# A change to a kernel

A Trainium2 kernel in raw Bass. Each change is traced through the code before it is run; then its result is given, and at the end why.

## The inputs

From the reference program:

~~~python
kernel_name = 'mk_prb_d2_jaxref_r8_cc28c2'
~~~

The reference program's inputs, by name, type and shape:

~~~text
L0_attn_x: float32 [4, 256, 256]
L0_attn_in_proj_w: float32 [1160, 256]
L0_attn_conv_w: float32 [640, 4]
L0_attn_conv_b: float32 [640]
L0_attn_dt_bias: float32 [8]
L0_attn_A_log: float32 [8]
L0_attn_D: float32 [8]
L0_attn_norm_w: float32 [512]
L0_attn_out_proj_w: float32 [256, 512]
L0_ffn_ln1_w: float32 [256]
L0_ffn_wq: float32 [256, 2048]
L0_ffn_wk: float32 [256, 512]
L0_ffn_wv: float32 [256, 512]
L0_ffn_wo: float32 [2048, 256]
L0_ffn_ln2_w: float32 [256]
L0_ffn_gate_w: float32 [256, 8]
L0_ffn_w1: float32 [8, 256, 1024]
L0_ffn_w2: float32 [8, 1024, 256]
L0_ffn_w3: float32 [8, 256, 1024]
L1_attn_in_proj_w: float32 [256, 1344]
L1_attn_conv_w: float32 [768, 4]
L1_attn_conv_b: float32 [768]
L1_attn_A_log: float32 [64]
L1_attn_D: float32 [64]
L1_attn_dt_bias: float32 [64]
L1_attn_norm_w: float32 [512]
L1_attn_out_proj_w: float32 [512, 256]
L1_ffn_gate_w: float32 [16, 256]
L1_ffn_w_gate: float32 [16, 176, 256]
L1_ffn_w_up: float32 [16, 176, 256]
L1_ffn_w_down: float32 [16, 256, 176]
~~~

## The kernel

This version passes the check below. Parts that the changes do not touch are left out, as marked.

~~~python
from contextlib import ExitStack
import numpy as np
import concourse.bass as bass
from concourse import mybir
from concourse.alu_op_type import AluOpType as ALU
F32 = mybir.dt.float32
F32R = mybir.dt.float32r
BF16 = mybir.dt.bfloat16
ACT = mybir.ActivationFunctionType
X = mybir.AxisListType.X
P = 128
B, S, H = 4, 256, 256
T = B * S
KH = H // P
HALF = 512
NHALF = T // HALF
# ... lines 17 to 33 left out
SMALL = [("ident", P), ("mask", P), ("eps", 2), ("ln1_w", KH), ("ln2_w", KH), ("gw0", KH * X0), ("gw1", KH * X1),
         ("lower0", X0 * X0), ("lower1", X1 * X1), ("conv0_b", 6), ("dt0", 2), ("d0", NE0), ("conv1_b", 6), ("dt1", 2),
         ("d1", NE1), ("norm0_w", NE0), ("norm1_w", NE1), ("delta1", Q1)]
def half(hf):
    return slice(hf * HALF, (hf + 1) * HALF)
# ... lines 39 to 43 left out
def wait_after(eng, sem, n):
    if not (isinstance(n, int) and n <= 0):
        eng.wait_ge(sem, n)
# ... lines 47 to 50 left out
def norm_phase(nc, new, name, src, dst, ones, ident, eps, centred, weight=None, hi=None, lo=None, ahead=()):
# ... lines 52 to 55 left out
    with ExitStack() as ctx:
        sb, sem = new(ctx)
        xc = sb("xc", [P, n, T]) if centred else src
        sq = sb("sq", [P, n, T])
# ... lines 60 to 65 left out
        paired, squares_paired, sums, centre, squared, sq_sums, stds, rstds, diagonals, spread, normed, his, los = (
            sem(s) for s in ("paired", "squares_paired", "sums", "centre", "squared", "sq_sums", "stds", "rstds", "diagonals", "spread", "normed", "his", "los"))
        ahead_loaded, ahead_his = [sem(f"ahead_loaded{i}") for i in range(len(ahead))], [sem(f"ahead_his{i}") for i in range(len(ahead))]
        nc.scalar.preload_act_table(ACT.Sqrt)
        block = ctx.enter_context(nc.Block())
        @block.sync
        def _(sp):
            for i, w in enumerate(ahead):
                load_and_split(nc, w, sp=sp, loaded=ahead_loaded[i])
        @block.tensor
        def _(pe):
            if centred:
                for hf in range(NHALF):
                    pe.wait_ge(paired, hf + 1)
                    nc.tensor.matmul(ps_mean[:, hf], ones, pair[:, half(hf)], start=True, stop=True).then_inc(sums, 1)
            for hf in range(NHALF):
                pe.wait_ge(squares_paired, hf + 1)
                for t in range(NT):
                    tok = slice((hf * NT + t) * P, (hf * NT + t + 1) * P)
                    mm = nc.tensor.matmul(ps_sq[:, hf, t:t + 1], sq[:, 0, tok], ones[:, 0:1], start=True, stop=True)
                mm.then_inc(sq_sums, 1)
            for hf in range(NHALF):
                pe.wait_ge(diagonals, hf + 1)
                nc.tensor.matmul(ps_r[:, hf], ones, diagonal[:, hf * NT:(hf + 1) * NT].rearrange("p t c -> p (t c)"),
                                 start=True, stop=True).then_inc(spread, 1)
        @block.scalar
        def _(act):
            for hf in range(NHALF):
                if centred:
                    act.wait_ge(centre, hf + 1)
                nc.scalar.activation(sq[:, :, half(hf)], xc[:, :, half(hf)], ACT.Square).then_inc(squared, 1)
            for i, w in enumerate(ahead):
                load_and_split(nc, w, act=act, loaded=ahead_loaded[i], his=ahead_his[i])
            for hf in range(NHALF):
                act.wait_ge(sq_sums, hf + 1)
                nc.scalar.activation(std[:, hf * NT:(hf + 1) * NT], ps_sq[:, hf, 0:NT], ACT.Sqrt, bias=eps, scale=1.0 / width).then_inc(stds, 1)
            if hi is not None:
                for hf in range(NHALF):
                    act.wait_ge(normed, hf + 1)
                    nc.scalar.activation(hi[:, :, half(hf)], dst[:, :, half(hf)], ACT.Copy).then_inc(his, 1)
        def split_lo(engine, eng, hf):
            eng.wait_ge(his, hf + 1)
            engine.tensor_tensor(lo[:, :, half(hf)], dst[:, :, half(hf)], hi[:, :, half(hf)].bitcast(F32), ALU.subtract).then_inc(los, 1)
        @block.gpsimd
        def _(pool):
            for i, w in enumerate(ahead):
                load_and_split(nc, w, pool=pool, his=ahead_his[i])
            if hi is not None:
                split_lo(nc.gpsimd, pool, 0)
        @block.vector
        def _(dve):
            def pair_squares(hf):
                dve.wait_ge(squared, hf + 1)
                nc.vector.tensor_tensor(sq[:, 0, half(hf)], sq[:, 0, half(hf)], sq[:, 1, half(hf)], ALU.add).then_inc(squares_paired, 1)
            if centred:
                for hf in range(NHALF):
                    nc.vector.tensor_tensor(pair[:, half(hf)], src[:, 0, half(hf)], src[:, 1, half(hf)], ALU.add).then_inc(paired, 1)
# ... lines 123 to 130 left out
            for hf in range(NHALF):
# ... lines 132 to 135 left out
                nc.vector.tensor_tensor(diagonal[:, part], ident.unsqueeze(1).to_broadcast([P, NT, P]),
                                        rstd[:, part].unsqueeze(2).to_broadcast([P, NT, P]), ALU.mult).then_inc(diagonals, 1)
            if centred:
                dve.wait_ge(centre, NHALF)
            for hf in range(NHALF):
                dve.wait_ge(spread, hf + 1)
# ... lines 142 to 151 left out
def load_and_split(nc, w, sp=None, act=None, pool=None, loaded=None, his=None):
    w_dram, raw, hi, lo = w
    if sp:
        sp.dma_start(raw, w_dram.rearrange("(k p) n -> p k n", p=P)).then_inc(loaded, 16)
# ... lines 156 to 161 left out
def mixer_project(nc, new, name, w_hi, w_lo, cw_dram, xn_hi, xn_lo, conv_outs, gate_s, dt, cp, dt_rows, tiles, mup, dcol, bias_col,
# ... lines 163 to 165 left out
    with ExitStack() as ctx:
        sb, sem = new(ctx)
# ... lines 168 to 176 left out
        (loaded, cw_ready, projected, conv_took, gate_took, dt_took, pads, taps, silued, magnitude, exped, summed, logged, rest,
         corrected, dt_ready, a_capped, a_exp, a_ready, exponents, decays, cleared, copied, zeroed, cps, sent) = (sem(s) for s in (
# ... lines 179 to 181 left out
        block = ctx.enter_context(nc.Block())
# ... lines 183 to 193 left out
        def _(sp):
            sp.dma_start(cw[:], cw_dram).then_inc(loaded, 16)
            sp.wait_ge(zeroed, 1)
            sp.dma_start(da_dram.rearrange("c h l -> h c l"), by_chunk(decay)).then_inc(sent, 16)
            if router:
                router.sp(sp)
            sp.wait_ge(sent, 16)
        @block.gpsimd
        def _(pool):
            nc.gpsimd.memset(padded[:, :, :, 0:KCONV - 1], 0.0).then_inc(pads, 1)
            pool.wait_ge(rest, 1)
            pool.wait_ge(logged, 1)
            nc.gpsimd.tensor_tensor(dt_l, dt_l, dt_u, ALU.subtract).then_inc(corrected, 1)
            pool.wait_ge(dt_ready, 1)
            nc.gpsimd.memset(starts, 0.0).then_inc(cleared, 1)
            pool.wait_ge(cleared, 1)
            pool.wait_ge(decays, 1)
            nc.gpsimd.tensor_copy(by_chunk(starts)[:, :, 0:1], by_chunk(decay)[:, :, 0:1]).then_inc(copied, 1)
            pool.wait_ge(copied, 1)
            nc.gpsimd.memset(by_chunk(decay)[:, :, 0:1], 0.0).then_inc(zeroed, 1)
            if router:
                pool.wait_ge(zeroed, 1)
                router.pool(pool)
        @block.tensor
        def _(pe):
            for n, (kind, c0, m, i, hf) in enumerate(blocks):
                f = slice(c0, c0 + m)
                if router and n == 4:
                    router.pe_1(pe)
                if n >= BANKS:
                    for semaphore, count in readers(n - BANKS):
                        pe.wait_ge(semaphore, count)
                for k in range(KH):
                    mm = product3(nc, ps[0:m, n % BANKS], w_hi[:, k, f], w_lo[:, k, f],
                                  xn_hi[:, k, half(hf)], xn_lo[:, k, half(hf)], k == 0, k == KH - 1)
                mm.then_inc(projected, 1)
            if router:
                router.pe_2(pe)
        @block.scalar
        def _(act):
            def take_conv(j):
                i = convs[j]
                mc = conv_outs[i].shape[0]
                for hf in range(NHALF):
# ... lines 238 to 250 left out
            def gates(i):
                for hf in range(NHALF):
                    n = block_of("gate", i, hf)
                    act.wait_ge(projected, n)
                    nc.scalar.activation(gate_s[:, i, half(hf)], ps[:, (n - 1) % BANKS], ACT.Silu, scale=mup[0]).then_inc(gate_took, 1)
# ... lines 256 to 285 left out
        def _(dve):
            done = [0]
            def convolve(j):
# ... lines 289 to 291 left out
                for k in range(KCONV - 1):
                    if k:
                        dve.wait_ge(taps, done[0])
                    nc.vector.scalar_tensor_tensor(out=acc[0:mc, j % 2], in0=padded[0:mc, i, :, k:k + S], scalar=cw[0:mc, i, k:k + 1],
                                                   in1=acc[0:mc, j % 2], op0=ALU.mult, op1=ALU.add).then_inc(taps, 1)
# ... lines 297 to 300 left out
            for hf in range(NHALF):
                n = block_of("conv" if dt_alone is None else "dt", dt_tile, hf)
                dve.wait_ge(projected, n)
                src = ps[DT, (n - 1) % BANKS]
                dst = dt_x[:, half(hf)] if dt_alone is None else dt_alone(dt_x, hf)
                src = src if dt_alone is None else src.rearrange("p (b c l) -> p b c l", b=2, l=Q)
                nc.vector.tensor_scalar(dst, src, dcol[DT, 0:1], None, ALU.add).then_inc(dt_took, 1)
            dve.wait_ge(dt_took, NHALF)
# ... lines 309 to 312 left out
            nc.vector.tensor_scalar(dt_u, dt_e, 1.0, None, ALU.add).then_inc(summed, 1)
            convolve(1)
            dve.wait_ge(logged, 1)
            nc.vector.scalar_tensor_tensor(out=dt_u, in0=dt_u, scalar=-1.0, in1=dt_e, op0=ALU.add, op1=ALU.subtract).then_inc(rest, 1)
# ... lines 317 to 322 left out
            nc.vector.scalar_tensor_tensor(out=dt, in0=dt_x, scalar=0.0, in1=dt_l, op0=ALU.max, op1=ALU.add).then_inc(dt_ready, 1)
# ... lines 324 to 331 left out
            nc.vector.tensor_tensor_scan(cp, decay, starts, 0.0, ALU.mult, ALU.add).then_inc(cps, 1)
# ... lines 333 to 335 left out
def turn_phase(nc, new, name, conv_x, bt, dt, cp, DT, x_tok, b_tok, dt_tok, cp_tok, ident, addends=None):
    n, nh = bt.shape[0], DT.stop - DT.start
    with ExitStack() as ctx:
        sb, sem = new(ctx)
        ps_x = ctx.enter_context(nc.psum_tensor(name + "_ps_x", [P, 2, HALF], F32))
        ps_b = ctx.enter_context(nc.psum_tensor(name + "_ps_b", [P, 2, HALF], F32))
        x_turned, b_turned, x_copied, b_copied = (sem(s) for s in ("x_turned", "b_turned", "x_copied", "b_copied"))
        block = ctx.enter_context(nc.Block())
        @block.gpsimd
        def _(pool):
            if addends:
                a, b = addends
                nc.gpsimd.tensor_tensor(a[:], a[:], b[:], ALU.add)
        @block.tensor
        def _(pe):
            for t in range(TT):
                tok = slice(t * P, (t + 1) * P)
                if t >= 2:
                    wait_after(pe, x_copied, t - 1)
                for c in range(len(conv_x)):
                    mm = nc.tensor.transpose(ps_x[:, t % 2, c * P:(c + 1) * P], conv_x[c][:, tok], ident)
                mm.then_inc(x_turned, 1)
                if t >= 2:
                    wait_after(pe, b_copied, t - 1)
                o = ps_b[:, t % 2]
                nc.tensor.transpose(o[:, 0:n], bt[:, tok], ident[0:n, 0:n])
                nc.tensor.transpose(o[:, n:n + nh], dt[:, tok], ident[DT, DT])
                nc.tensor.transpose(o[:, n + nh:n + 2 * nh], cp[:, tok], ident[DT, DT]).then_inc(b_turned, 1)
        @block.scalar
        def _(act):
            for t in range(TT):
                act.wait_ge(x_turned, t + 1)
                nc.scalar.activation(x_tok[:, t, :], ps_x[:, t % 2], ACT.Copy).then_inc(x_copied, 1)
        @block.vector
        def _(dve):
            for t in range(TT):
                dve.wait_ge(b_turned, t + 1)
                o = ps_b[:, t % 2]
                nc.vector.tensor_copy(b_tok[:, t, :], o[:, 0:n])
                nc.vector.tensor_copy(dt_tok[:, t, :], o[:, n:n + nh])
                nc.vector.tensor_copy(cp_tok[:, t, :], o[:, n + nh:n + 2 * nh]).then_inc(b_copied, 1)
class Scan0:
    def __init__(self, nc, ctx, new, conv_x, bt, ct, x_tok, b_tok, dt_tok, cp_tok, da_dram, d_col, y_t, ident):
        sb, sem = new(ctx)
        self.nc, self.conv_x, self.bt, self.ct, self.x_tok, self.b_tok, self.dt_tok, self.cp_tok = nc, conv_x, bt, ct, x_tok, b_tok, dt_tok, cp_tok
        self.da_dram, self.d_col, self.y_t, self.ident = da_dram, d_col, y_t, ident
# ... lines 382 to 388 left out
        (self.delta_made, self.ld_da, self.staged, self.g_made, self.scanned, self.m_made, self.xd_made, self.xdec_made, self.y_made,
         self.s_made, self.s_kept, self.o_made, self.o_scaled, self.y_kept, self.turned, self.y_out) = (sem(s) for s in (
# ... lines 391 to 416 left out
    def pe_step(self, pe, b, c, t, s):
# ... lines 418 to 436 left out
        if (t, s) == (2, 0):
# ... lines 438 to 442 left out
            for i in range(NE0):
                mm = nc.tensor.transpose(self.ps[:, 1, i * P:(i + 1) * P], self.y_tok[:, i * P:(i + 1) * P], self.ident)
            mm.then_inc(self.turned, 1)
    def dve_start(self, dve):
        self.nc.vector.tensor_copy(self.delta[:].rearrange("p (h l) -> p h l", l=Q0),
                                   self.ident.unsqueeze(1).to_broadcast([P, NH0, Q0])).then_inc(self.delta_made, 1)
        dve.wait_ge(self.delta_made, 1)
    def dve_step(self, dve, b, c, t, s):
        nc, q = self.nc, 2 * b + c
        if (t, s) == (0, 0):
            dve.wait_ge(self.ld_da, 16 * (q + 1))
            wait_after(dve, self.y_made, q)
            nc.vector.tensor_tensor_scan(self.m[:].rearrange("p h l -> p (h l)"), self.da[:], self.delta[:], 0.0,
                                         ALU.mult, ALU.add).then_inc(self.scanned, 1)
# ... lines 457 to 477 left out
        if (t, s) == (1, 2) and c == 1:
            dve.wait_ge(self.o_scaled, b + 1)
            dve.wait_ge(self.y_made, q + 1)
            nc.vector.tensor_tensor(self.y_tok[:], self.ps[:, 0], self.through[:], ALU.add).then_inc(self.y_kept, 1)
        if (t, s) == (2, 1):
            dve.wait_ge(self.turned, q + 1)
            tok = bass.ds(q * Q0, Q0)
            for i in range(NE0):
                op = nc.vector.scalar_tensor_tensor(out=self.y_t[:, i, tok], in0=self.conv_x[i][:, tok], scalar=self.d_col[:, i:i + 1],
                                                    in1=self.ps[:, 1, i * P:(i + 1) * P], op0=ALU.mult, op1=ALU.add)
            op.then_inc(self.y_out, 1)
class Router:
    def __init__(self, nc, ctx, new, name, h_t, gw, lower, w_dram, ident, X_, TOP, renorm, memory=None):
        sb, sem = new(ctx)
        self.nc, self.h_t, self.gw, self.lower, self.w_dram, self.ident, self.X_, self.TOP, self.renorm = nc, h_t, gw, lower, w_dram, ident, X_, TOP, renorm
        self.d, self.e, self.w, self.rank = (sb(s, [P, TT, X_]) for s in ("d", "e", "w", "rank"))
        self.mx, self.den, self.rden = sb("mx", [P, TT]), sb("den", [P, TT]), sb("rden", [P, TT])
        memory = sb("pairs", [P, 2, TT * X_ * X_])[:] if memory is None else memory
# ... lines 496 to 498 left out
        self.logits, self.shifted, self.exped, self.weighed, self.turned, self.copied, self.sent, self.chain, self.shared, self.equal, self.before, self.greater, self.counted = (
            sem(s) for s in ("logits", "shifted", "exped", "weighed", "turned", "copied", "sent", "chain", "shared", "equal",
# ... lines 501 to 509 left out
    def pe_2(self, pe):
        pe.wait_ge(self.weighed, 1)
        for t in range(TT):
            mm = self.nc.tensor.transpose(self.ps[0:self.X_, 1 - t // 4, (t % 4) * P:(t % 4 + 1) * P], self.w[:, t, :], self.ident)
# ... lines 514 to 517 left out
    def act_2(self, act):
        act.wait_ge(self.turned, 1)
        for hf in range(NHALF):
            op = self.nc.scalar.activation(self.w_t[:, half(hf)], self.ps[0:self.X_, 1 - hf], ACT.Copy)
        op.then_inc(self.copied, 1)
    def sp(self, sp):
        sp.wait_ge(self.copied, 1)
        sp.dma_start(self.w_dram, self.w_t[:]).then_inc(self.sent, 16)
# ... lines 526 to 549 left out
    def pool(self, pool):
# ... lines 551 to 555 left out
        nc.gpsimd.tensor_tensor(self.gt, self.gt, self.eq, ALU.add).then_inc(self.counted, 1)
    def dve_3(self, dve):
        nc, X_, e, w = self.nc, self.X_, self.e, self.w
        wide = [P, TT, X_]
        dve.wait_ge(self.counted, 1)
        self.link(dve, nc.vector.reduce_sum(self.rank[:], self.gt, axis=X))
        op = nc.vector.scalar_tensor_tensor(out=w[:], in0=self.rank[:], scalar=self.TOP - 0.5, in1=e[:], op0=ALU.is_lt, op1=ALU.mult)
        if self.renorm:
            self.link(dve, op)
            self.link(dve, nc.vector.reduce_sum(self.den[:], w[:], axis=X))
# ... lines 566 to 572 stand in the diff
        sb, sem = new(ctx)
        w_raw = sb("w_raw", [P, n, H])
        w_hi, w_lo = sb("w_hi", [P, n, H], F32R), sb("w_lo", [P, n, H], F32R)
        g = sb("g", [P, n, T])
        g_hi, g_lo = sb("g_hi", [P, n, T], F32R), sb("g_lo", [P, n, T], F32R)
        std, rstd, diagonal = sb("std", [P, TT]), sb("rstd", [P, TT]), sb("diagonal", [P, TT, P])
        factor = sb("factor", [P, T])
        ps = ctx.enter_context(nc.psum_tensor(name + "_ps", [P, KH, NHALF, HALF], F32))
# ... lines 581 to 594 stand in the diff
                act.wait_ge(gated, hf * n + k + 1)
                nc.scalar.activation(g_hi[:, k, half(hf)], g[:, k, half(hf)], ACT.Copy).then_inc(g_his, 1)
            for hf in range(NHALF):
                for k in range(n):
                    high(hf, k)
                    if hf == 0 and k == 1:
                        act.wait_ge(loaded, 16)
                        for i in range(n):
                            op = nc.scalar.activation(w_hi[:, i], w_raw[:, i], ACT.Copy, scale=norm_w[:, i:i + 1])
                        op.then_inc(w_his, 1)
                nc.scalar.activation(sq[:, :, half(hf)], (g if gate_first else y_t)[:, :, half(hf)], ACT.Square).then_inc(squared, 1)
            for hf in range(NHALF):
                act.wait_ge(sq_sums, hf + 1)
                nc.scalar.activation(std[:, hf * NT:(hf + 1) * NT], ps_sq[:, hf, 0:NT], ACT.Sqrt, bias=eps, scale=1.0 / (n * P)).then_inc(stds, 1)
                act.wait_ge(spread, hf + 1)
                nc.scalar.activation(factor[:, half(hf)], ps_r[:, hf], ACT.Copy).then_inc(factors, 1)
        @block.gpsimd
        def _(pool):
            for hf in range(NHALF):
                pool.wait_ge(squared, hf + 1)
                nc.gpsimd.tensor_tensor(sq[:, 0:n // 2, half(hf)], sq[:, 0:n // 2, half(hf)], sq[:, n // 2:, half(hf)],
                                        ALU.add).then_inc(paired, 1)
# ... lines 617 to 623 stand in the diff
                pe.wait_ge(paired, hf + 1)
                for t in range(NT):
                    tok = slice((hf * NT + t) * P, (hf * NT + t + 1) * P)
                    for k in range(n // 2):
                        mm = nc.tensor.matmul(ps_sq[:, hf, t:t + 1], sq[:, k, tok], ones[:, 0:1], start=k == 0, stop=k == n // 2 - 1)
                mm.then_inc(sq_sums, 1)
            def spread_factor(hf):
                pe.wait_ge(diagonals, hf + 1)
                nc.tensor.matmul(ps_r[:, hf], ones, diagonal[:, hf * NT:(hf + 1) * NT].rearrange("p t c -> p (t c)"),
                                 start=True, stop=True).then_inc(spread, 1)
            def product(hf, k):
                pe.wait_ge(g_los, hf * n + k + 1)
                for d in range(KH):
                    f = slice(d * P, (d + 1) * P)
                    mm = product3(nc, ps[:, d, hf], w_hi[:, k, f], w_lo[:, k, f], g_hi[:, k, half(hf)], g_lo[:, k, half(hf)],
                                  k == 0, k == n - 1)
                    if k == n - 1:
                        mm.then_inc(made, 1)
# ... lines 642 to 653 left out
        def _(dve):
            def gate(hf, k):
                nc.vector.tensor_tensor(g[:, k, half(hf)], y_t[:, k, half(hf)], gate_s[:, k, half(hf)], ALU.mult).then_inc(gated, 1)
            def low(hf, k):
                dve.wait_ge(g_his, hf * n + k + 1)
                nc.vector.tensor_tensor(g_lo[:, k, half(hf)], g[:, k, half(hf)], g_hi[:, k, half(hf)].bitcast(F32), ALU.subtract).then_inc(g_los, 1)
            def invert(hf):
# ... lines 661 to 664 left out
                nc.vector.tensor_tensor(diagonal[:, part], ident.unsqueeze(1).to_broadcast([P, NT, P]),
                                        rstd[:, part].unsqueeze(2).to_broadcast([P, NT, P]), ALU.mult).then_inc(diagonals, 1)
# ... lines 667 to 671 left out
            for k in range(n):
                op = nc.vector.scalar_tensor_tensor(out=w_lo[:, k], in0=w_raw[:, k], scalar=norm_w[:, k:k + 1], in1=w_hi[:, k].bitcast(F32),
# ... lines 674 to 676 left out
            low(0, 3)
            for k in range(n):
                gate(1, k)
                if k > 0:
                    low(1, k - 1)
            low(1, n - 1)
            for hf in range(NHALF):
                invert(hf)
                dve.wait_ge(factors, hf + 1)
                for d in range(KH):
# ... lines 687 to 693 stand in the diff
        (_, _, wk_hi, wk_lo), (_, _, wv_hi, wv_lo) = wk, wv
        ps = ctx.enter_context(nc.psum_tensor("kv_ps", [P, 8, HALF], F32))
        made, low_took, high_took, v_took, zeroed = (
            sem(s) for s in ("made", "low_took", "high_took", "v_took", "zeroed"))
        block = ctx.enter_context(nc.Block())
        nk = KT * NHALF
        @block.gpsimd
        def _(pool):
            nc.gpsimd.memset(kz[D:P, 0], 0.0)
            nc.gpsimd.memset(kz[0:D, 1], 0.0).then_inc(zeroed, 1)
        @block.tensor
        def _(pe):
            for n in range(nk + TT):
                if n >= 8:
                    wait_after(pe, low_took, n - 7)
                    wait_after(pe, high_took, n - 7)
                for k in range(KH):
                    if n < nk:
                        f = slice(n // 2 * P, (n // 2 + 1) * P)
                        mm = product3(nc, ps[:, n % 8], wk_hi[:, k, f], wk_lo[:, k, f],
                                      hn_hi[:, k, half(n % 2)], hn_lo[:, k, half(n % 2)], k == 0, k == KH - 1)
                    else:
                        tok = slice((n - nk) * P, (n - nk + 1) * P)
                        mm = product3(nc, ps[:, n % 8], hn_hi[:, k, tok], hn_lo[:, k, tok],
                                      wv_hi[:, k], wv_lo[:, k], k == 0, k == KH - 1)
                mm.then_inc(made, 1)
        @block.scalar
        def _(act):
            for n in range(nk):
                act.wait_ge(made, n + 1)
                nc.scalar.activation(kz[0:D, 0, n // 2, half(n % 2)], ps[0:D, n % 8], ACT.Copy).then_inc(low_took, 1)
            for t in range(0, TT, 2):
                act.wait_ge(made, nk + t + 1)
                nc.scalar.activation(v_tok[:, t, :], ps[:, (nk + t) % 8], ACT.Copy).then_inc(v_took, 1)
        @block.vector
        def _(dve):
            for n in range(nk):
                dve.wait_ge(made, n + 1)
                nc.vector.tensor_copy(kz[D:P, 1, n // 2, half(n % 2)], ps[D:P, n % 8]).then_inc(high_took, 1)
            for t in range(1, TT, 2):
                dve.wait_ge(made, nk + t + 1)
                nc.vector.tensor_copy(v_tok[:, t, :], ps[:, (nk + t) % 8])
def attention_phase(nc, new, io, hn_hi, hn_lo, kz, v_tok, xn, h_t, ident, ident_bf, mask_bf):
# ... lines 737 to 740 left out
    with ExitStack() as ctx:
        sb, sem = new(ctx)
# ... lines 743 to 758 left out
        ld_q, ld_o = [sem("ld_q0"), sem("ld_q1")], [sem("ld_o0"), sem("ld_o1")]
        (wq_his, wq_los, wo_his, wo_los, q_made, q_taken, v_staged, s_made, maxed, nb_made, exp_made, inverted, p_made,
         ta_made, tb_made, pta_copied, ptb_copied, o_made, o_his, o_los, wo_made, wo_taken, copied) = (
            sem(s) for s in ("wq_his", "wq_los", "wo_his", "wo_los", "q_made", "q_taken", "v_staged", "s_made", "maxed",
# ... lines 763 to 765 left out
        block = ctx.enter_context(nc.Block())
# ... lines 767 to 777 left out
        def _(sp):
            def load(m, i):
                j, slot = NI * m + i, i % 2
                wait_after(sp, wq_los, j - 1)
                sp.dma_start(wq_raw[:, slot], io["wq_tiles"][bass.ds(j, 1)].rearrange("a p k n -> p (a k) n")).then_inc(ld_q[slot], 16)
                wait_after(sp, wo_los, j - 1)
                sp.dma_start(wo_raw[:, slot], io["wo_tiles"][bass.ds(j, 1)].rearrange("a p n -> p (a n)")).then_inc(ld_o[slot], 16)
            for i in range(NI):
                load(0, i)
            with sp.Fori(1, KT) as m:
                for i in range(NI):
                    load(m, i)
# ... lines 790 to 814 left out
        def _(pe):
            def project_q(m, i, hf):
# ... lines 817 to 821 left out
                for k in range(KH):
                    mm = product3(nc, ps_a[:], wq_hi[:, i % 2, k], wq_lo[:, i % 2, k],
                                  hn_hi[:, k, half(hf)], hn_lo[:, k, half(hf)], k == 0, k == KH - 1)
                mm.then_inc(q_made, 1)
            def project_o(m, i, hf, d, queries):
# ... lines 827 to 835 left out
                product3(nc, ps_a[:], wo_hi[:, i % 2, f], wo_lo[:, i % 2, f],
                         o_hi[:, i % 2, half(hf)], o_lo[:, i % 2, half(hf)], True, True).then_inc(wo_made, 1)
# ... lines 838 to 851 left out
            def turn(m, i, b):
# ... lines 853 to 856 left out
                for h in range(2):
                    nc.tensor.transpose(ps_t[:, 0, 2 * h * P:(2 * h + 1) * P], p[:, (4 + h) * P:(5 + h) * P], ident)
                    mm = nc.tensor.transpose(ps_t[:, 0, (2 * h + 1) * P:(2 * h + 2) * P], p[:, 2 * h * P:(2 * h + 1) * P], ident)
                mm.then_inc(ta_made, 1)
                wait_after(pe, ptb_copied, u)
                for h in range(2):
                    mm = nc.tensor.transpose(ps_t[:, 1, h * P:(h + 1) * P], p[:, (2 * h + 1) * P:(2 * h + 2) * P], ident)
# ... lines 864 to 876 left out
            for hf in range(NHALF):
# ... lines 878 to 903 left out
        def _(act):
# ... lines 905 to 914 left out
            def take_q(m, i, hf):
                j = NI * m + i
                act.wait_ge(q_made, 2 * j + hf + 1)
                nc.scalar.activation(q[:, i % 2, half(hf)], ps_a[:], ACT.Copy).then_inc(q_taken, 1)
# ... lines 919 to 937 left out
            for hf in range(NHALF):
# ... lines 939 to 958 left out
        def _(dve):
# ... lines 960 to 984 left out
            def take_projection(m, i, hf, d):
                dve.wait_ge(wo_made, 4 * (NI * m + i) + 2 * hf + d + 1)
                nc.vector.tensor_tensor(h_t[:, d, half(hf)], ps_a[:], h_t[:, d, half(hf)], ALU.add).then_inc(wo_taken, 1)
# ... lines 988 to 1016 left out
class Experts:
    def __init__(self, nc, ctx, new, name, w_dram, func, t_hi, t_lo, acc):
        sb, sem = new(ctx)
        self.nc, self.w_dram, self.func, self.t_hi, self.t_lo, self.acc = nc, w_dram, func, t_hi, t_lo, acc
# ... lines 1021 to 1028 left out
        self.ld_ab, self.ld_c = [sem("ld_ab0"), sem("ld_ab1")], [sem("ld_c0"), sem("ld_c1")]
        (self.ab_his, self.ab_los, self.c_his, self.c_los, self.u_made, self.r_made, self.rc_made, self.g_made, self.g_his,
         self.g_los, self.y_made, self.y_added) = (
            sem(s) for s in ("ab_his", "ab_los", "c_his", "c_los", "u_made", "r_made", "rc_made", "g_made", "g_his", "g_los",
# ... lines 1033 to 1040 left out
        nc, (hf, j), n = self.nc, divmod(s, 2), 4 * t + s
# ... lines 1042 to 1051 left out
        nc, (hf, j), n = self.nc, divmod(s, 2), 4 * t + s
# ... lines 1053 to 1100 left out
        (hf, j), n = divmod(s, 2), 4 * t + s
# ... lines 1102 to 1133 left out
def experts0_and_scan0_phase(nc, new, io, t_hi, t_lo, cw_dram, x_t, scan_operands):
    NT = FT0 // 2
    NX = X0 // B
    with ExitStack() as ctx:
        sb, sem = new(ctx)
# ... lines 1139 to 1141 left out
        ld_router = [sem("ld_router0"), sem("ld_router1")]
        block = ctx.enter_context(nc.Block())
# ... lines 1144 to 1149 left out
        def _(sp):
            for t in range(NX * NT):
                for j in range(2):
                    x.load(sp, t, j)
            with sp.Fori(1, B) as b:
                for t in range(NX * NT):
                    for j in range(2):
                        x.load(sp, NX * NT * b + t, j)
        @block.tensor
        def _(pe):
            for b, first, last in turns(pe, B):
                for c, t, s in steps():
                    turn = NT * (NX * b + c) + t
                    x.up(pe, turn, s)
                    scan.pe_step(pe, b, c, t, s)
                    x.down_behind(pe, turn, s, first and c == 0 and t == 0)
            x.pe_end(pe, NT * X0 - 1)
        @block.scalar
        def _(act):
            def load_router(e, slot):
                act.dma_start(router[:, slot], cw_dram[bass.ds(e, 1)].partition_broadcast(P)).then_inc(ld_router[slot], 16)
            load_router(0, 0)
            scan.act_start(act)
            x.act_start(act)
            load_router(1, 1)
            for b, first, last in turns(act, B):
                for c, t, s in steps():
                    e = NX * b + c
                    x.activate(act, NT * e + t, s, last and c == NX - 1 and t == NT - 1)
                    x.split_g_hi(act, NT * e + t, s)
                    scan.act_step(act, b, c, t, s, last)
                    if t == NT - 1 and s == 3 and not last:
                        act.wait_ge(x.rc_made, 4 * NT * (e + 1))
                        load_router(e + NX, c)
        @block.gpsimd
        def _(pool):
            for b, first, last in turns(pool, B):
                for c, t, s in steps():
                    if t == 0 and s == 0:
                        pool.wait_ge(ld_router[c], 16 * (b + 1))
                    x.pool_step(pool, NT * (NX * b + c) + t, s, router[:, c, half(s // 2)])
                    scan.pool_step(pool, b, c, t, s)
        @block.vector
        def _(dve):
            scan.dve_start(dve)
            for b, first, last in turns(dve, B):
                for c, t, s in steps():
                    turn = NT * (NX * b + c) + t
                    x.dve_prepare(dve, turn, s, first and c == 0 and t == 0, last and c == NX - 1 and t == NT - 1)
                    x.gate(dve, turn, s)
                    x.split_g(dve, turn, s)
                    scan.dve_step(dve, b, c, t, s)
            x.dve_end(dve, NT * X0 - 1)
# ... lines 1203 to 1218 left out
def experts1_and_scan1_phase(nc, new, io, t_hi, t_lo, cw_dram, x_t, router, scan_operands):
    NT = FT1 // 2
    with ExitStack() as ctx:
        sb, sem = new(ctx)
        x = Experts(nc, ctx, new, "x1", io["x1_w"], ACT.Silu, t_hi, t_lo, x_t)
        scan = Scan1(nc, ctx, new, *scan_operands)
        ld_router = [sem("ld_router0"), sem("ld_router1")]
        nc.scalar.preload_act_table(ACT.Silu)
        block = ctx.enter_context(nc.Block())
        @block.sync
        def _(sp):
            for t in range(NT):
                for j in range(2):
                    x.load(sp, t, j)
                    if t > 0:
                        sp.wait_ge(x.rc_made, 4 * (t - 1) + 3 + j)
                    for e, a, z in router_segments(2 * t + j):
                        sp.dma_start(router[a:z, j], cw_dram[e:e + 1].partition_broadcast(z - a)).then_inc(ld_router[j], 16)
                if t == 0:
                    scan.load_first_tot(sp)
        @block.tensor
        def _(pe):
            for t, first, last, chunk, more in turns_beside_chunks(pe, NT, NC1):
                for s in range(4):
                    x.up(pe, t, s)
                    if chunk:
                        scan.pe_place(pe, t, s, 0)
                    x.down_behind(pe, t, s, first)
                    if chunk:
                        scan.pe_place(pe, t, s, 1)
            x.pe_end(pe, NT - 1)
        @block.scalar
        def _(act):
            scan.act_start(act)
            x.act_start(act)
            for t, first, last, chunk, more in turns_beside_chunks(act, NT, NC1):
                for s in range(4):
                    x.activate(act, t, s, last)
                    if chunk:
                        scan.take_y(act, t, s)
                    x.split_g_hi(act, t, s)
                    if first and s == 0:
                        act.wait_ge(scan.cleared, 1)
                        scan.spread_x(act, 0)
                    if chunk:
                        scan.act_step(act, t, s, more)
        @block.gpsimd
        def _(pool):
            scan.pool_start(pool)
            for t, first, last, chunk, more in turns_beside_chunks(pool, NT, NC1):
                for s in range(4):
                    if s < 2:
                        pool.wait_ge(ld_router[s], 32 * (t + 1))
                    x.pool_step(pool, t, s, router[:, s % 2, half(s // 2)])
                    if chunk:
                        scan.pool_step(pool, t, s, more)
        @block.vector
        def _(dve):
            scan.dve_start(dve)
            for t, first, last, chunk, more in turns_beside_chunks(dve, NT, NC1):
                for s in range(4):
                    x.dve_prepare(dve, t, s, first, last)
                    if first and s == 0:
                        scan.scan_decays(dve, 0)
                    if chunk and s == 0:
                        scan.weigh_decays(dve, t)
                    x.gate(dve, t, s)
                    if chunk:
                        scan.keep_early(dve, t, s)
                    x.split_g(dve, t, s)
                    if chunk:
                        scan.dve_step(dve, t, s, more)
            x.dve_end(dve, NT - 1)
class Scan1:
    HL = NH1 * Q1
    HQ, HG = 4, NH1 // 4
    def __init__(self, nc, ctx, new, conv_x, bt, ct, x_tok, b_tok, dt_tok, cp_tok, da_dram, tot_dram, delta_col, d_col, y_t, ident):
        sb, sem = new(ctx)
        self.nc, self.conv_x, self.bt, self.ct, self.x_tok, self.b_tok, self.dt_tok, self.cp_tok = nc, conv_x, bt, ct, x_tok, b_tok, dt_tok, cp_tok
        self.da_dram, self.tot_dram, self.delta_col, self.d_col, self.y_t, self.ident = da_dram, tot_dram, delta_col, d_col, y_t, ident
# ... lines 1299 to 1307 left out
        (self.tot_sent, self.delta_made, self.ld_tot, self.ld_da, self.bc_staged, self.b_staged, self.g_made, self.scanned,
         self.m_made, self.xd_made, self.xbd_made, self.xdec_made, self.y_made, self.s_made, self.decayed, self.s_kept, self.o_made,
         self.o_scaled, self.y_kept, self.last_kept, self.turned, self.y_out, self.cleared, self.state_clear) = (sem(s) for s in (
# ... lines 1311 to 1378 left out
    def pe_place(self, pe, c, s, place):
# ... lines 1380 to 1408 left out
        if (s, place) == (2, 1):
            pe.wait_ge(self.s_kept, B * c + 1)
            pe.wait_ge(self.y_kept, c + 1)
            for t in range(NE1):
                nc.tensor.matmul(ps[:, t * P:(t + 1) * P], self.through[:, t * P:(t + 1) * P], self.ident, start=t == 0, stop=False)
            for b in range(B):
                mm = nc.tensor.matmul(ps.rearrange("p (h b l) -> p h b l", b=B, l=Q1)[:, :, b], self.y_in[:, b], self.ident,
# ... lines 1416 to 1423 left out
    def scan_decays(self, dve, c):
        dve.wait_ge(self.ld_da, 64 * (c + 1))
        wait_after(dve, self.y_made, c)
        self.nc.vector.tensor_tensor_scan(self.m[:].rearrange("p h l -> p (h l)"), self.da[:], self.delta[:], 0.0,
                                          ALU.mult, ALU.add).then_inc(self.scanned, 1)
# ... lines 1429 to 1442 left out
    def keep_state(self, dve, c, b):
        dve.wait_ge(self.s_made, B * c + b + 1)
        dve.wait_ge(self.decayed, 2 * c + b // 2 + 1)
        self.nc.vector.tensor_tensor(self.state[:, b], self.ps[:, 0 if b in (1, 2) else 1], self.state[:, b], ALU.add).then_inc(self.s_kept, 1)
# ... lines 1447 to 1453 left out
    def dve_step(self, dve, c, s, more):
# ... lines 1455 to 1462 left out
        if s == 2:
# ... lines 1464 to 1467 left out
            for t in range(NE1):
                nat = self.y_t[:, t, :].rearrange("p (b c l) -> p b c l", b=B, l=Q1)[:, :, bass.ds(c, 1), :].rearrange("p b a l -> p b (a l)")
                op = nc.vector.scalar_tensor_tensor(out=nat, in0=self.conv_x[t][:, tok].rearrange("p (b l) -> p b l", b=B),
                                                    scalar=self.d_col[:, t:t + 1],
                                                    in1=self.ps[:, 1, t * P:(t + 1) * P].rearrange("p (b l) -> p b l", b=B),
                                                    op0=ALU.mult, op1=ALU.add)
# ... lines 1474 to 1478 left out
def program(nc, io, out):
    count = [0]
    def new(ctx):
# ... lines 1482 to 1486 left out
        def sem(name):
            mine.append(nc.alloc_semaphore(f"s{n}_{name}"))
            return mine[-1]
# ... lines 1490 to 1494 left out
        return sb, sem
    def weights(sb, name, memory=None):
        n = io[name].shape[1]
        raw = sb(name, [P, KH, n])[:] if memory is None else memory[:, 0:KH * n].rearrange("p (k n) -> p k n", k=KH)
        return io[name], raw, sb(name + "_hi", [P, KH, n], F32R), sb(name + "_lo", [P, KH, n], F32R)
    with ExitStack() as whole:
        sb, sem = new(whole)
# ... lines 1502 to 1506 left out
        x_t = sb("x", [P, KH, T])
        xn = sb("xn", [P, KH, T])
        xn_hi, xn_lo = sb("xn_hi", [P, KH, T], F32R), sb("xn_lo", [P, KH, T], F32R)
        ones, small = sb("ones", [P, P]), sb("small", [P, sum(width for _, width in SMALL)])
# ... lines 1511 to 1515 left out
        ident, mask_f, eps, delta1 = (at[key] for key in ("ident", "mask", "eps", "delta1"))
        ln1_w, ln2_w, norm0_w, norm1_w = (at[key] for key in ("ln1_w", "ln2_w", "norm0_w", "norm1_w"))
# ... lines 1518 to 1521 left out
        ld, ready = sem("ld"), sem("ready")
        with nc.Block() as block:
            @block.sync
            def _(sp):
                sp.dma_start(x_t[:], io["x"]).then_inc(ld, 16)
            @block.scalar
            def _(act):
                act.dma_start(small[:], io["small"]).then_inc(ready, 16)
            @block.vector
            def _(dve):
                nc.vector.memset(ones[:], 1.0)
                dve.wait_ge(ready, 16)
                nc.vector.tensor_copy(ident_bf[:], ident)
                nc.vector.tensor_copy(mask_bf[:], mask_f)
            @block.gpsimd
            def _(pool):
                pool.wait_ge(ld, 16)
        ones_, ident_ = ones[:], ident
        norm_phase(nc, new, "n0", x_t, xn, ones_, ident_, eps[:, 0:1], True, hi=xn_hi, lo=xn_lo)
        with ExitStack() as layer:
            sbl, _ = new(layer)
            h_t = sbl("h_t", [P, KH, T])
            with ExitStack() as att:
# ... lines 1545 to 1548 left out
                with ExitStack() as kv:
                    sbk, _ = new(kv)
                    wk, wv = weights(sbk, "wk"), weights(sbk, "wv")
                    norm_phase(nc, new, "n1", xn, hn, ones_, ident_, eps[:, 0:1], False, weight=ln1_w, hi=hn_hi, lo=hn_lo, ahead=(wk, wv))
                    keys_values_phase(nc, new, wk, wv, hn_hi, hn_lo, kz, v_tok)
                attention_phase(nc, new, io, hn_hi, hn_lo, kz, v_tok, xn, h_t, ident_, ident_bf[:], mask_bf[:])
            with ExitStack() as mix:
                sbm, _ = new(mix)
                gate_s, cx = sbm("gate_s", [P, NE0, T]), sbm("conv_x", [P, NE0, T])
                t_hi, t_lo = sbm("t_hi", [P, KH, T], F32R), sbm("t_lo", [P, KH, T], F32R)
                conv_x = [cx[:, i] for i in range(NE0)]
# ... lines 1560 to 1563 left out
                with ExitStack() as steps:
# ... lines 1565 to 1568 left out
                    norm_phase(nc, new, "n2", h_t, xn, ones_, ident_, eps[:, 0:1], False, weight=ln2_w, hi=t_hi, lo=t_lo, ahead=(w_in,))
# ... lines 1570 to 1573 left out
                    mixer_project(nc, new, "m0", w_in[2], w_in[3], io["conv0_w"], xn_hi, xn_lo, conv_x + [bt, ct], gate_s, dt, cp,
                                  (5, DT, None), tiles, (1.0, 1.0), dt0, conv0_b, da0_dram, Q0, lambda ap: ap.rearrange("p (b s) -> p b s", b=B),
                                  ("r0", xn, gw0, lower0, cw0_dram, ident_, X0, TOP0, True,
                                   unused[:, 0:2 * TT * X0 * X0].rearrange("p (a n) -> p a n", a=2)))
                    turn_phase(nc, new, "t0", conv_x, bt, dt, cp, DT, x_tok, b_tok, dt_tok, cp_tok, ident_, addends=(x_t, h_t))
                y_t = sbm("y_t", [P, NE0, T])
                experts0_and_scan0_phase(nc, new, io, t_hi, t_lo, cw0_dram, x_t,
                                         (conv_x, bt, ct, x_tok, b_tok, dt_tok, cp_tok, da0_dram, d0, y_t, ident_))
                mixer_out_phase(nc, new, "o0", y_t, gate_s, norm0_w, io["out0_w"], x_t, cx, ones_, ident_, eps[:, 1:2], True)
        with ExitStack() as layer:
            sbl, _ = new(layer)
            gate_s = sbl("gate_s", [P, NE1, T])
            with ExitStack() as mix:
                sbm, _ = new(mix)
                cx = sbm("conv_x", [P, NE1, T])
                conv_x = [cx[:, i] for i in range(NE1)]
# ... lines 1590 to 1593 left out
                with ExitStack() as steps:
                    sbs, _ = new(steps)
                    dt, cp = sbs("dt", [P, T])[DT, :], sbs("cp", [P, T])[DT, :]
                    unused = x_tok[:].rearrange("p t n -> p (t n)")
                    w_in = weights(sbs, "in1_w", unused)
                    norm_phase(nc, new, "n3", x_t, xn, ones_, ident_, eps[:, 0:1], True, hi=xn_hi, lo=xn_lo, ahead=(w_in,))
                    tiles = [("dt", 10 * P, NH1, -1), conv(4), conv(5), conv(0), gate(0), conv(1), gate(1), conv(2), gate(2), conv(3), gate(3)]
                    by_chunk = lambda ap: ap.rearrange("p (c b l) -> p b c l", b=B, l=Q1)
                    mixer_project(nc, new, "m1", w_in[2], w_in[3], io["conv1_w"], xn_hi, xn_lo, conv_x + [bt, ct], gate_s, dt, cp,
                                  (-1, DT, lambda ap, hf: by_chunk(ap)[:, 2 * hf:2 * hf + 2]), tiles, (0.25, 0.5), dt1, conv1_b,
                                  da1_dram, Q1, by_chunk, ("r1", xn, gw1, lower1, cw1_dram, ident_, X1, TOP1, False,
                                   unused[:, 0:2 * TT * X1 * X1].rearrange("p (a n) -> p a n", a=2)))
                    turn_phase(nc, new, "t1", conv_x, bt, dt, cp, DT, x_tok, b_tok, dt_tok, cp_tok, ident_)
# ... lines 1607 to 1619 stand in the diff
    def col(v, n):
        return np.ascontiguousarray(v.reshape(n, P).T)
    def kpn(w):
        return np.ascontiguousarray(w.reshape(KH, P, -1).transpose(1, 0, 2))
    a = {}
    a["x"] = np.ascontiguousarray(g["L0_attn_x"].reshape(T, KH, P).transpose(2, 1, 0))
    a["in0_w"] = np.ascontiguousarray(g["L0_attn_in_proj_w"].T)
    a["in1_w"] = np.ascontiguousarray(g["L1_attn_in_proj_w"])
    a["out0_w"] = np.ascontiguousarray(g["L0_attn_out_proj_w"].T)
    a["out1_w"] = np.ascontiguousarray(g["L1_attn_out_proj_w"])
# ... lines 1630 to 1643 left out
    a["norm0_w"], a["norm1_w"] = col(g["L0_attn_norm_w"], NE0), col(g["L1_attn_norm_w"], NE1)
# ... lines 1645 to 1658 left out
    a["ident"] = np.eye(P, dtype=f32)
    a["mask"] = np.where(np.arange(P)[None, :] > np.arange(P)[:, None], f32(NEG_MASK), f32(0)).astype(f32)
    a["eps"] = np.tile(np.array([[1e-5, 1e-6]], f32), (P, 1))
    a["lower0"] = np.tile(np.tril(np.ones((X0, X0), f32), -1)[None], (P, 1, 1))
    a["lower1"] = np.tile(np.tril(np.ones((X1, X1), f32), -1)[None], (P, 1, 1))
# ... lines 1664 to 1666 left out
def build(nc, arrays):
    io = {k: nc.dram_tensor(f"in_{k}", v.shape, mybir.dt.from_np(v.dtype), kind="ExternalInput").ap() for k, v in arrays.items()}
    out = nc.dram_tensor("out_x", (P, KH, T), F32, kind="ExternalOutput").ap()
    program(nc, io, out)
# ... lines 1671 to 1679 left out
~~~

## The check

Each version is built for the chip and then run in the instruction-level simulator with its race detector on. The run must end, and the outputs must be finite and agree with the reference within bounds. A version can fail by a data race, a semaphore race, a deadlock, NaN or inf, wrong values, a read of memory that it has not written, or a refusal by the build. The simulator fills memory that was never written with NaN and refuses most reads of bytes that still belong to an earlier tile. The race detector takes semaphore waits and drains, with what follows from them, as order. Queue order serves between TensorE's matmuls and transposes, except in the row-tile case below; on another engine it does not order a compute instruction's write after an earlier compute instruction's read, whatever the distance. It also counts as data races, when nothing orders them, two engines on one PSUM bank and 32-partition quadrant, reads included; two matmuls from different row tiles of one tiling mode into one bank and quadrant; and two Pool instructions in which different Q7 cores both read or both write the same 16 partitions, the cores being counted from each operand's start partition. A wait on an engine's compute instruction covers its earlier compute instructions. Most reads of SBUF or PSUM bytes last written under another tensor's name are refused, padding included.

## Change 1, to the kernel above

~~~diff
--- before.py
+++ after.py
@@ -566,7 +566,7 @@
             self.link(dve, nc.vector.reciprocal(self.rden[:], self.den[:]))
             op = nc.vector.tensor_tensor(w[:], w[:], self.rden[:].unsqueeze(2).to_broadcast(wide), ALU.mult)
         op.then_inc(self.weighed, 1)
-def mixer_out_phase(nc, new, name, y_t, gate_s, norm_w, w_dram, x_t, sq, ones, ident, eps, gate_first):
+def mixer_out_phase(nc, new, name, y_t, gate_s, norm_w, w_dram, x_t, sq, ones, ident, eps, gate_first, out=None):
     n = y_t.shape[1]
     NT = TT // NHALF
     with ExitStack() as ctx:
@@ -581,14 +581,19 @@
         ps_sq = ctx.enter_context(nc.psum_tensor(name + "_ps_sq", [P, NHALF, HALF], F32))
         ps_r = ctx.enter_context(nc.psum_tensor(name + "_ps_r", [P, NHALF, HALF], F32))
         (loaded, w_his, w_los, gated, g_his, g_los, squared, paired, sq_sums, stds, rstds, diagonals, spread, factors,
-         made, scaled) = (sem(s) for s in (
+         made, scaled, added, stored) = (sem(s) for s in (
             "loaded", "w_his", "w_los", "gated", "g_his", "g_los", "squared", "paired", "sq_sums", "stds", "rstds",
-            "diagonals", "spread", "factors", "made", "scaled"))
+            "diagonals", "spread", "factors", "made", "scaled", "added", "stored"))
         nc.scalar.preload_act_table(ACT.Sqrt)
         block = ctx.enter_context(nc.Block())
         @block.sync
         def _(sp):
             sp.dma_start(w_raw[:], w_dram.rearrange("(k p) n -> p k n", p=P)).then_inc(loaded, 16)
+            if out is not None:
+                for hf in range(NHALF):
+                    sp.wait_ge(added, (hf + 1) * KH)
+                    sp.dma_start(out[:, :, half(hf)], x_t[:, :, half(hf)]).then_inc(stored, 16)
+                sp.wait_ge(stored, 16 * NHALF)
         @block.scalar
         def _(act):
             def high(hf, k):
@@ -617,7 +622,7 @@
             for hf in range(NHALF):
                 for d in range(KH - hf):
                     pool.wait_ge(scaled, hf * KH + d + 1)
-                    nc.gpsimd.tensor_tensor(x_t[:, d, half(hf)], g[:, d, half(hf)], x_t[:, d, half(hf)], ALU.add)
+                    nc.gpsimd.tensor_tensor(x_t[:, d, half(hf)], g[:, d, half(hf)], x_t[:, d, half(hf)], ALU.add).then_inc(added, 1)
         @block.tensor
         def _(pe):
             def statistics(hf):
@@ -687,7 +692,7 @@
                     dve.wait_ge(made, hf * KH + d + 1)
                     nc.vector.tensor_tensor(g[:, d, half(hf)], ps[:, d, hf], factor[:, half(hf)], ALU.mult).then_inc(scaled, 1)
             dve.wait_ge(scaled, NHALF * KH)
-            nc.vector.tensor_tensor(x_t[:, KH - 1, half(1)], g[:, KH - 1, half(1)], x_t[:, KH - 1, half(1)], ALU.add)
+            nc.vector.tensor_tensor(x_t[:, KH - 1, half(1)], g[:, KH - 1, half(1)], x_t[:, KH - 1, half(1)], ALU.add).then_inc(added, 1)
 def keys_values_phase(nc, new, wk, wv, hn_hi, hn_lo, kz, v_tok):
     with ExitStack() as ctx:
         sb, sem = new(ctx)
@@ -1607,13 +1612,7 @@
                 y_t = sbm("y_t", [P, NE1, T])
                 experts1_and_scan1_phase(nc, new, io, xn_hi, xn_lo, cw1_dram, x_t, xn,
                                          (conv_x, bt, ct, x_tok, b_tok, dt_tok, cp_tok, da1_dram, tot1_dram, delta1, d1, y_t, ident_))
-                mixer_out_phase(nc, new, "o1", y_t, gate_s, norm1_w, io["out1_w"], x_t, cx, ones_, ident_, eps[:, 0:1], False)
-        stored = sem("stored")
-        with nc.Block() as block:
-            @block.sync
-            def _(sp):
-                sp.dma_start(out, x_t[:]).then_inc(stored, 16)
-                sp.wait_ge(stored, 16)
+                mixer_out_phase(nc, new, "o1", y_t, gate_s, norm1_w, io["out1_w"], x_t, cx, ones_, ident_, eps[:, 0:1], False, out)
 def layout(inputs):
     f32 = np.float32
     g = {k: np.asarray(v) for k, v in inputs.items()}
~~~

### Trace

**Step 1. Hunks in order.**
- Signature of `mixer_out_phase`: adds `out=None`.
- Two more semaphores, `added` and `stored`. When `out` is given, the sync block issues two DMAs from `x_t[:, :, half(hf)]` to `out[:, :, half(hf)]`. They are gated by `added` at `(hf + 1) * KH`, and a final wait takes `stored` at `16 * NHALF`.
- Pool's residual adds into `x_t` gain `.then_inc(added, 1)`.
- VectorE's last residual add into `x_t` gains `.then_inc(added, 1)`.
- `program`: the closing block with its single store is removed, and the "o1" call passes `out`.

**Step 2. Constants.** P = 128, H = 256, so KH = 2. T = 1024, HALF = 512, NHALF = 2. `x_t` is [128, 2, 1024] fp32, and `out` has shape (P, KH, T). Each store moves [128, 2, 512] from SBUF to DRAM with equal dtypes and shapes. The partition is dim 0 on both sides and the last dim is contiguous, so a DMA from the sync queue is legal. The slices 0:512 and 512:1024 cover `out` exactly once.

**Step 3. Who increments `added`.** Pool runs `for d in range(KH - hf)`. With hf = 0, d takes 0 and 1. With hf = 1, d takes 0 only. That makes three increments:
- P1 for `x_t[:, 0, 0:512]`, after `scaled` >= 1;
- P2 for `x_t[:, 1, 0:512]`, after `scaled` >= 2;
- P3 for `x_t[:, 0, 512:1024]`, after `scaled` >= 3.

VectorE gives one more, V, for `x_t[:, 1, 512:1024]`, after `dve.wait_ge(scaled, NHALF * KH)`, which is 4. The total is 4, equal to the second threshold (1 + 1) * 2. No deadlock arises from the count.

**Step 4. The second wait.** `added` >= 4 needs P1, P2, P3 and V together. All four blocks of `x_t` are then written, so the store of half 1 is ordered after both of its writers. This wait has exactly one set of increments that meets it.

**Step 5. The first wait.** `sp.wait_ge(added, 2)` is meant to mean P1 and P2. Can V be one of the first two? That depends on whether V is ordered after P2. VectorE's program is: `invert(0)`, wait `factors` 1, wait `made` 1, multiply giving `scaled` 1, wait `made` 2, multiply giving `scaled` 2; then `invert(1)`, wait `factors` 2, wait `made` 3 and multiply, wait `made` 4 and multiply; then wait `scaled` 4 and issue V. The increments of `scaled` come from VectorE itself.

**Step 6. Does one of those waits lead back to P1 or P2?** `factors` comes from ScalarE after `spread` and after its `sq_sums` and `stds` work. `spread` comes from TensorE after `diagonals`, which VectorE makes. `sq_sums` comes from TensorE after `pe.wait_ge(paired, hf + 1)`. `paired` is a Pool increment, but Pool's first loop issues both `paired` instructions before any residual add. Reaching `paired` = 2 therefore says nothing about P1 or P2, which come later on that queue. `made` comes from TensorE's `product`, gated by `g_los`, and `g_los` comes from VectorE after `g_his`. The printed part of ScalarE's program waits on `gated`, `loaded`, `sq_sums` and `spread`, none made by the adds. The middle of TensorE's program and the body of `invert` are partly left out. `added` is read by the sync queue alone, and before this change the residual adds carried no increment at all. Since no semaphore other than `added` is raised by the adds, which are Pool's last instructions in the block, and the sync queue alone waits on `added` and on its own `stored`, no hidden wait can depend on P1 or P2. V is unordered with all three Pool increments.

**Step 7. A bad schedule by hand.** Let P1 finish, giving `added` = 1, while P2 is still running or delayed. VectorE needs nothing from Pool's adds, so it can complete its four multiplies and V, giving `added` = 2. The sync queue passes its first wait and stores `x_t[:, :, 0:512]` while P2 still writes `x_t[:, 1, 0:512]`. Even V followed by P1 reaches 2. The usual timing probably favours P1 and P2, because VectorE still has `invert(1)` and a round trip through TensorE and ScalarE ahead of it. That is only timing, and it establishes no order. The wait at 2 can be met by {P1, P2} or {P1, V}, which is a semaphore race. The overlapping read and write are its consequence.

**Step 8. The "o0" call.** `out` is None there, so `added` is incremented four times with no wait on it. Nothing can be met by different increments in that call. The first faulty wait is in "o1".

**Step 9. `stored`.** Two DMAs may share it in flight. The Trainium skill's DMA page says that intermediate counts do not identify which bytes have landed, and that only the full increment does. The only wait is at 32, the full sum of both DMAs, so that sharing closes. The wait stands inside the block, so the end of the kernel is covered.

**Step 10. The removed block.** It took with it `sp.wait_ge(stored, 16)`, now replaced by the wait at 32, and the block boundary that ordered the store after every write of `x_t`. In the new code only `added` carries that order for this phase's residual adds. It suffices for half 1 by step 4 and fails for half 0 by step 7. The new stores read `x_t` under its own name, and nothing writes `x_t` after the adds.

**Step 11. Weighing.** The fault is structural: one counter is fed by two engines and waited on at an intermediate value. Between Pool and VectorE here the race detector takes only waits and drains as order, so lucky timing does not hide it. The matching data race on `x_t[:, 1, 0:512]` has the same root. It is less direct, because the ambiguous wait comes before the store is issued. The forecast is a semaphore race on `added` at 2, with a data race report as the next possibility.

Verdict before the run: it fails with a semaphore race (chance of passing: 5 in 100).

### Result

The version failed with a semaphore race.

~~~text
SemaphoreRace: DVE (I-12895) increments semaphore 140:s29_added from 3 to 4 and is not ordered after SP (I-12715)'s wait for it >= 2, which can be met by Pool (I-12759) (incremented it to 1), Pool (I-12761) (incremented it to 2) and also by Pool (I-12759) (incremented it to 1) and this update: on hardware the wait may pass after either.
~~~

## Trying a fix

Step 7 found it: SP's wait at 2 on `s29_added` is met by Pool's increments to 1 and 2, or by the first and DVE's I-12895, shown raising 3 to 4. Each writing engine needs its own semaphore, which leaves VectorE's add unserialised behind Pool.

~~~diff
--- before.py
+++ after.py
@@ -582,7 +582,7 @@
         ps_r = ctx.enter_context(nc.psum_tensor(name + "_ps_r", [P, NHALF, HALF], F32))
         (loaded, w_his, w_los, gated, g_his, g_los, squared, paired, sq_sums, stds, rstds, diagonals, spread, factors,
-         made, scaled, added, stored) = (sem(s) for s in (
+         made, scaled, added, last_added, stored) = (sem(s) for s in (
             "loaded", "w_his", "w_los", "gated", "g_his", "g_los", "squared", "paired", "sq_sums", "stds", "rstds",
-            "diagonals", "spread", "factors", "made", "scaled", "added", "stored"))
+            "diagonals", "spread", "factors", "made", "scaled", "added", "last_added", "stored"))
         nc.scalar.preload_act_table(ACT.Sqrt)
         block = ctx.enter_context(nc.Block())
@@ -592,5 +592,6 @@
             if out is not None:
                 for hf in range(NHALF):
-                    sp.wait_ge(added, (hf + 1) * KH)
+                    sp.wait_ge(added, (hf + 1) * KH - hf)
+                    wait_after(sp, last_added, hf)
                     sp.dma_start(out[:, :, half(hf)], x_t[:, :, half(hf)]).then_inc(stored, 16)
                 sp.wait_ge(stored, 16 * NHALF)
@@ -693,5 +694,5 @@
                     nc.vector.tensor_tensor(g[:, d, half(hf)], ps[:, d, hf], factor[:, half(hf)], ALU.mult).then_inc(scaled, 1)
             dve.wait_ge(scaled, NHALF * KH)
-            nc.vector.tensor_tensor(x_t[:, KH - 1, half(1)], g[:, KH - 1, half(1)], x_t[:, KH - 1, half(1)], ALU.add).then_inc(added, 1)
+            nc.vector.tensor_tensor(x_t[:, KH - 1, half(1)], g[:, KH - 1, half(1)], x_t[:, KH - 1, half(1)], ALU.add).then_inc(last_added, 1)
 def keys_values_phase(nc, new, wk, wv, hn_hi, hn_lo, kz, v_tok):
     with ExitStack() as ctx:
~~~

Pool alone raises `added`, so 2 means both adds of half 0, and its third increment follows those counted. Half 1 waits for `added` 3 and `last_added` 1, which cover its two writers; `wait_after` skips the count 0. The totals 3 and 1 are met, so no wait starves. One more semaphore is taken in each call. The remaining risk is a refusal around the shared `stored`, which is waited on only at its full 32. Chance of passing: 94 in 100.

The patched version passed the check.

The run confirms that the split counts leave no race in the simulator; the patched version was not run on a chip. The patch cures the fault and gives up neither the early store nor the overlap of VectorE's add with Pool's. "Each writing engine needs its own semaphore" is too strong: a `dve.wait_ge(added, 2)` before VectorE's add would also order its increment, at the cost of its overlap with Pool's first two adds, though no run tested it.

## Why change 1 failed

The rule, as the message gives it, is that a wait must not be one that different increments can meet; the check lists a semaphore race as a failure. Before the change the adds raised no semaphore, and the one store stood in a later block, behind the block boundary.

A chip could be harmed: engines run independently, so the store may read `x_t[:, 1, 0:512]` before its add lands. Such a schedule was not shown in a run.

The trace in hindsight. The forecast was right, and for the reported cause. Steps 6 and 7 decided it, and both hold: no wait of VectorE leads back to a residual add, and the set {P1, V} is the message's second set.

Step 6 met left-out lines of TensorE and `invert`, but did not rest on them, since the adds are Pool's last instructions in the block and raise no semaphore except `added`, which only the sync queue waits on. The result agrees. The data race on `x_t[:, 1, 0:512]`, named as the consequence, was not reported separately; the patched version passed without one.

To carry over. When a final store is split into parts gated by one counter, list every engine that increments the counter and ask whether each intermediate threshold can be met by another set. An increment from a second engine that can stand in for a counted one at an intermediate threshold, being ordered neither after the wait nor after the increments it counts, needs its own semaphore or a wait that orders it, unless the wait takes the full sum instead.
